# A change to a kernel

A Trainium2 kernel in raw Bass. Each change is traced through the code before it is run; then its result is given, and at the end why.

## The inputs

The reference program's inputs, by name, type and shape:

~~~text
x: float32 [4, 512, 512]
ctx_1024: float32 [4, 512, 256]
L0_attn_Wq: float32 [512, 512]
L0_attn_Wk: float32 [512, 512]
L0_attn_Wv: float32 [512, 512]
L0_attn_Wo: float32 [512, 512]
L0_attn_splat_positions: float32 [16, 8, 32]
L0_attn_splat_directions: float32 [16, 8, 32]
L0_attn_splat_log_scales: float32 [16, 8]
L0_attn_splat_log_amplitudes: float32 [16, 8]
L0_attn_directional_strength: float32 []
L0_attn_gsa_strength: float32 []
L0_xattn_in_proj_w: float32 [512, 256]
L0_xattn_conv_w: float32 [512, 4]
L0_xattn_conv_b: float32 [512]
L0_xattn_x_proj_w: float32 [48, 512]
L0_xattn_dt_proj_w: float32 [512, 16]
L0_xattn_dt_proj_b: float32 [512]
L0_xattn_A_log: float32 [512, 16]
L0_xattn_D: float32 [512]
L0_ffn_w_gate_up: float32 [4096, 512]
L0_ffn_w_proj: float32 [512, 2048]
~~~

## The kernel

This version passes the check below. Parts that the changes do not touch are left out, as marked.

~~~python
from contextlib import ExitStack
import concourse.bass as bass
from concourse import mybir
F32 = mybir.dt.float32
F32R = mybir.dt.float32r
BF16 = mybir.dt.bfloat16
F16 = mybir.dt.float16
ALU = mybir.AluOpType
ACT = mybir.ActivationFunctionType
AX_X = mybir.AxisListType.X
P = 128
B, S, H = 4, 512, 512
NH, D, NS = 16, 32, 8
DM, DI, DS, DR, DC = 256, 512, 16, 16, 4
HID = 4 * H
GS = 64
KT = H // P
KC = DM // P
NG = NH * D // P
HG = P // D
NT = HID // P
NQ = 3 * KT * P // GS
# ... lines 23 to 27 left out
F_RING = 3
def decoder_layer(nc, x, ctx_in, Wq, Wk, Wv, Wo, pos, dirs, log_scales, log_amps, dir_strength,
                  gsa_strength, in_proj, conv_w, conv_b, x_proj, dt_proj, dt_bias, A_log, D_skip,
                  w_gu, w_proj, out):
    with ExitStack() as stack:
        def sb(name, shape, dt=F32):
            return stack.enter_context(nc.sbuf_tensor(name, shape, dt))
        def sem(name):
            return stack.enter_context(nc.semaphore(name))
# ... lines 37 to 43 left out
        ps = stack.enter_context(nc.psum_tensor("ps", [P, 8, 512], F32))
        W = sb("W", [P, 4, KT, H])
        inT = sb("inT", [P, KC, DI])
        xpT = sb("xpT", [P, KT, P])
        dtT = sb("dtT", [P, DI])
        ident = sb("ident", [P, P])
        identb = sb("identb", [P, P], BF16)
# ... lines 51 to 60 left out
        POSSQ, NPD, NINV, AMP, DIRS, ONEMD, BL, ONEMB = range(8)
# ... lines 62 to 65 left out
        dA = sb("dA", [P, 2, 2, S])
        ST = sb("ST", [P, 2, 2, S])
# ... lines 68 to 70 left out
        X1 = sb("X1", [P, KT, H])
# ... lines 72 to 77 left out
        PT = sb("PT", [P, 2, HG, S])
        QKP = PT[:, 1, :, :].bitcast(F32R)
        U = PT[:, 0, :, :]
# ... lines 81 to 88 left out
        RD = sb("RD", [P, S])
        XD = sb("XD", [P, S])
        GU = sb("GU", [P, 2, KT, 2 * P], BF16)
        WP = sb("WP", [P, 2, H], F32R)
# ... lines 93 to 95 left out
        RS = sb("RS", [P, KT])
        KSUM = sb("KSUM", [P, 2])
        spare = sb("spare", [P, 1])
        s_par, s_const, s_consta, s_setup_pe = sem("s_par"), sem("s_const"), sem("s_consta"), sem("s_setup_pe")
# ... lines 100 to 108 stand in the diff
        s_gsa, s_dist, s_pj2, s_perp, s_gexp, s_gdir, s_aff = (sem(n) for n in (
            "s_gsa", "s_dist", "s_pj2", "s_perp", "s_gexp", "s_gdir", "s_aff"))
        s_kat, s_ka, s_kv, s_kvm, s_den, s_rden, s_num = (sem(n) for n in (
            "s_kat", "s_ka", "s_kv", "s_kvm", "s_den", "s_rden", "s_num"))
        s_lnd, s_wrd, s_lnden, s_qr0 = sem("s_lnd"), sem("s_wrd"), sem("s_lnden"), sem("s_qr0")
        s_stack = [sem(f"s_stack{i}") for i in range(2)]
        s_xs, s_mx, s_tm, s_br, s_brd = (sem(n) for n in ("s_xs", "s_mx", "s_tm", "s_br", "s_brd"))
        s_s, s_exp, s_pv, s_rd, s_nrm, s_at = (sem(n) for n in ("s_s", "s_exp", "s_pv", "s_rd", "s_nrm", "s_at"))
        s_op, s_r1, s_st, s_mv, s_ve, s_rs, s_lnx = (sem(n) for n in (
            "s_op", "s_r1", "s_st", "s_mv", "s_ve", "s_rs", "s_lnx"))
        s_z, s_gate, s_yt, s_r2, s_x2t, s_xh, s_xl = (sem(n) for n in (
            "s_z", "s_gate", "s_yt", "s_r2", "s_x2t", "s_xh", "s_xl"))
        s_gu = [sem(f"s_gu{i}") for i in range(2)]
        s_wp = [sem(f"s_wp{i}") for i in range(2)]
        s_gp, s_up, s_sg, s_h, s_hh, s_hl, s_sq, s_acc, s_dn = (sem(n) for n in (
            "s_gp", "s_up", "s_sg", "s_h", "s_hh", "s_hl", "s_sq", "s_acc", "s_dn"))
        s_rms, s_ms, s_inv, s_r3, s_out = (sem(n) for n in ("s_rms", "s_ms", "s_inv", "s_r3", "s_out"))
        s_cn, s_ct, s_ctc, s_ip, s_xp, s_cv, s_u = (sem(n) for n in (
            "s_cn", "s_ct", "s_ctc", "s_ip", "s_xp", "s_cv", "s_u"))
        s_xd, s_xdc, s_bcw, s_dt, s_abs, s_rel, s_spe, s_ln, s_dl, s_du, s_ya = (sem(n) for n in (
            "s_xd", "s_xdc", "s_bcw", "s_dt", "s_abs", "s_rel", "s_spe", "s_ln", "s_dl", "s_du", "s_ya"))
        s_bc = [sem(f"s_bc{i}") for i in range(2)]
        s_dA, s_dBu, s_scan, s_prod, s_yacc = (sem(n) for n in ("s_dA", "s_dBu", "s_scan", "s_prod", "s_yacc"))
        in_nat = XA[:, 0:2, :].rearrange("p a s -> p (a s)").rearrange("p (e d) -> p e d", d=DM)
        xp_nat = XA[:, 2, :]
        dt_nat = XA[:, 3, 0:KT * DR].rearrange("p (e r) -> p e r", r=DR)
        sp_pos, sp_dir, sp_tmp = (RD[:, 256 + i * D:256 + (i + 1) * D] for i in range(3))
# ... lines 136 to 165 stand in the diff
        early, late = all_halves[:HALVES_EARLY], all_halves[HALVES_EARLY:]
        EARLY_FROM = NT + 1 - HALVES_EARLY
        PROJ_PLACES = (*range(4, 13), 14)
        def tile_halves(t):
# ... lines 170 to 194 left out
        FILL_BANKS = (0, 2, 1, 0, 2, 1, 0, 1, 6, 7, 0, 1, 6, 7, 6, 7)
        GU_USES = NT // 2
        @block.sync
        def _(sp):
            def load_small():
# ... lines 200 to 215 left out
                ):
                    sp.dma_start(dst, src, allow_slow_non_contiguous=True).then_inc(s_par, 16)
                    n += 1
                assert n == N_PAR
            def load_x(b):
                since(sp, s_r1, KT * b)
                sp.dma_start(XIN[:, :, :], x[b].rearrange("(r p) c -> p r c", p=P)).then_inc(s_x, 16)
            def load_ctx(bb):
                since(sp, s_ct, KC * bb)
                sp.dma_start(CN[:, :, :], ctx_in[bb].rearrange("(r p) c -> p r c", p=P)).then_inc(s_cn, 16)
            def load_bc(bb, n):
                if type(bb) is not int or bb > 0 or n >= 2:
                    sp.wait_ge(s_prod, half(bb, n - 2, 1) + 1)
                sp.wait_ge(s_bcw, 16 * bb + 16)
                rows = bc_rows[bb].rearrange("(z n) s -> z n s", z=2)[:, n, :]
                sp.dma_start(BC[:, n % 2, :, :], rows.partition_broadcast(P)).then_inc(s_bc[n % 2], 16)
            def store_bc(bb):
                sp.wait_ge(s_xdc, bb + 1)
                sp.dma_start(bc_rows[bb], XD[DR:DR + 2 * DS, :]).then_inc(s_bcw, 16)
            def load_stack(b, j):
                i = j % 2
                if j >= 2:
                    sp.wait_ge(s_s, 2 * KT * NG * b + 2 * KT * (j - 1))
                else:
                    sp.wait_ge(s_part[j], 32 * KT * b + 64)
                for r, (zq, zk) in enumerate(((0, 0), (0, 1), (1, 0))):
                    for z, dst, part in ((0, QS[i], zq), (1, KS[i], zk)):
                        src = qk_parts[b, z, part, P * j:P * j + P, :].rearrange("(h p) s -> p h s", p=D)
                        sp.dma_start(dst[D * r:D * r + D, :, :].bitcast(F32), src).then_inc(s_stack[i], 16)
# ... lines 245 to 248 left out
            def attention_phase(b, last=False):
# ... lines 250 to 254 left out
                for u, (j, z) in enumerate(UNITS):
                    sp.wait_ge(s_hi, 2 * NG * b + u + 1)
                    sp.dma_start(qk_parts[b, z, 0, P * j:P * j + P, :], QKP[:, u % 2, :].bitcast(F32)).then_inc(s_part[u % 2], 16)
                    sp.wait_ge(s_lo, 2 * NG * b + u + 1)
                    sp.dma_start(qk_parts[b, z, 1, P * j:P * j + P, :], QKP[:, 2 + u % 2, :].bitcast(F32)).then_inc(s_part[u % 2], 16)
# ... lines 260 to 267 left out
            def ffn_phase(b, last):
                for t in range(NT):
                    if t >= 2:
                        sp.wait_ge(s_up, NT * b + t - 1)
                    sp.dma_start(GU[:, t % 2, :, :].rearrange("p k c -> p (k c)"), gu_tiles[t]).then_inc(s_gu[t % 2], 16)
                    if t >= 2:
                        sp.wait_ge(s_dn, NT * b + t - 1)
                    sp.dma_start(WP[:, t % 2, :].bitcast(F32), proj_tiles[t]).then_inc(s_wp[t % 2], 16)
# ... lines 276 to 281 left out
                        load_next_bc(b + 1, tile_halves(t))
                if not last:
                    load_next_bc(b + 1, tile_halves(NT))
                for rt in range(KT):
# ... lines 286 to 292 stand in the diff
                sp.dma_start(w[:, 2, :, :], w_proj.rearrange("(k p) c -> p k c", p=P)[:, :, bass.ds(t * P, P)]).then_inc(s_wt[a], 16)
            def store_weights(t):
                sp.wait_ge(s_wev, 2 * t + 1)
                sp.dma_start(gu_tiles[t], GUo[:, :]).then_inc(s_wst[0], 16)
                sp.wait_ge(s_wev, 2 * t + 2)
                sp.dma_start(proj_tiles[t], WPo.bitcast(F32)).then_inc(s_wst[1], 16)
# ... lines 299 to 302 left out
            for m, w in enumerate((Wq, Wk, Wv, Wo)):
                sp.dma_start(W[:, m, :, :], w.rearrange("(k p) n -> p k n", p=P)).then_inc(s_W, 16)
            sp.wait_ge(s_setup, SETUP_AMP)
            sp.dma_start(amp_bounce, lamp[0:NH, :]).then_inc(s_bounce, 16)
            sp.wait_ge(s_bounce, 16)
            sp.dma_start(par[:, AMP:AMP + 1], amp_bounce.rearrange("h (n o) -> (h n) o", o=1)).then_inc(s_bounce, 16)
            def weight_pair(i, last):
                for a in range(2):
                    t = 2 * i + a
                    if not last:
                        load_weights(t + 2, a)
                    if type(t) is not int or t > 0:
                        store_weights(t - 1)
            weight_pair(0, False)
# ... lines 317 to 328 left out
            for s in s_wst:
                sp.wait_ge(s, 16 * NT)
# ... lines 331 to 336 left out
            sp.wait_ge(s_out, 16 * KT * B)
        @block.gpsimd
        def _(pool):
            def dBu(bb, n, a):
# ... lines 341 to 345 left out
                nc.gpsimd.tensor_tensor(ST[:, a, :, :], DU[:, 2 * a:2 * a + 2, :],
                                        BC[:, n % 2, 0:1, :].broadcast_to((P, 2, S)), ALU.mult).then_inc(s_dBu, 1)
# ... lines 348 to 351 left out
            def add_y(bb, n, a):
# ... lines 353 to 359 left out
                nc.gpsimd.tensor_tensor(ya, ya, ST[:, a, :, :], ALU.add).then_inc(s_yacc, 1)
            def attention_phase(b):
# ... lines 362 to 368 left out
                def low_part(u):
# ... lines 370 to 372 left out
                    nc.gpsimd.tensor_tensor(QKP[:, 2 + u % 2, :], PT[:, 0, u % 2, :], QKP[:, u % 2, :].bitcast(F32),
                                            ALU.subtract).then_inc(s_lo, 1)
# ... lines 375 to 381 left out
                for z in range(2):
                    pool.wait_ge(s_dist, 2 * b + z + 1)
                    pool.wait_ge(s_pj2, 2 * b + z + 1)
                    nc.gpsimd.tensor_tensor(X1[:, 2 * z + 1, :], X1[:, 2 * z, :], X1[:, 2 * z + 1, :], ALU.subtract).then_inc(s_perp, 1)
# ... lines 386 to 391 left out
            def ffn_phase(b, last):
                rstd(b, 1)
                for t in range(NT):
# ... lines 395 to 400 left out
                    dst = RD[:, :] if t == 0 else SQ
# ... lines 402 to 405 left out
                    else:
                        nc.gpsimd.tensor_tensor(RD[:, :], RD[:, :], SQ, ALU.add).then_inc(s_acc, 1)
# ... lines 408 to 414 left out
            def link(ins):
                made[0] += 1
                ins.then_inc(s_pool, 1)
                pool.wait_ge(s_pool, made[0])
            for buf in (xpT[:, :, :], dtT[:, :], ident[:, :], ones_bd[:, :], pos_bd[:, :, :], dir_bd[:, :, :]):
                link(nc.gpsimd.memset(buf, 0.0))
# ... lines 421 to 426 stand in the diff
                link(nc.gpsimd.memset(ones_bd[D * h:D * h + D, NS * h:NS * h + NS], 1.0))
            link(nc.gpsimd.affine_select(out=ident[:, :], in_=ident[:, :], compare_op=ALU.not_equal, fill=1.0, base=0,
                                         pattern=[[-1, P]], channel_multiplier=1))
            link(nc.gpsimd.affine_select(out=head_mask[:, :, :], in_=head_mask[:, :, :], compare_op=ALU.is_ge, fill=0.0,
                                         base=0, pattern=[[-NS, NH], [0, D]], channel_multiplier=1))
# ... lines 432 to 457 stand in the diff
                attention_phase(b)
                ffn_phase(b, False)
            attention_phase(B - 1)
            ffn_phase(B - 1, True)
        @block.scalar
        def _(act):
            def exp_dA(bb, n, a):
                g = half(bb, n, a)
                act.wait_ge(s_dl, bb + 1)
                if type(bb) is not int or bb > 0 or n > 0:
                    act.wait_ge(s_scan, g - 1)
                for e in range(2):
                    last = nc.scalar.activation(dA[:, a, e, 1:S], DL[:, 2 * a + e, 1:S], ACT.Exp,
                                                scale=Aneg[:, 2 * a + e, n:n + 1])
                last.then_inc(s_dA, 1)
            def prep_context(bb):
                for k in range(KC):
                    act.wait_ge(s_ct, KC * bb + k + 1)
                    nc.scalar.copy(CT[:, k, :], ps[:, 4 + k, :]).then_inc(s_ctc, 1)
            def prep_in(bb, e):
                act.wait_ge(s_ip, KT * bb + e + 1)
                bank = ps[:, 4 + (2 + e) % 4, :]
                nc.scalar.copy(XP[:, e, :], bank).then_inc(s_xp, 1)
                nc.scalar.activation(U[:, e, :], bank, ACT.Identity, bias=chan[:, 0, e:e + 1],
                                     scale=convw[:, e, DC - 1:DC]).then_inc(s_xp, 1)
            def prep_u(bb, e):
                act.wait_ge(s_cv, 3 * KT * bb + 3 * (e + 1))
                nc.scalar.activation(U[:, e, :], U[:, e, :], ACT.Silu).then_inc(s_u, 1)
# ... lines 486 to 492 stand in the diff
                    since(act, s_dA, 2 * DS * bb)
                nc.scalar.activation(DL[:, e, :], dt_bank(bb, e), ACT.Abs, bias=chan[:, 1, e:e + 1]).then_inc(s_abs, 1)
            def softplus_exp(bb):
                act.wait_ge(s_abs, KT * bb + KT)
                nc.scalar.activation(DL[:, :, :], DL[:, :, :], ACT.Exp, scale=-1.0).then_inc(s_spe, 1)
# ... lines 498 to 500 left out
            def prep_skip(bb, e):
                act.wait_ge(s_u, KT * bb + e + 1)
                nc.scalar.activation(YA[:, e, :], U[:, e, :], ACT.Copy, scale=chan[:, 2, e:e + 1]).then_inc(s_ya, 1)
            def bias_row(b, j):
                act.wait_ge(s_tm, NG * b + j + 1)
                since(act, s_brd, 16 * NG * b + 16 * j)
# ... lines 507 to 509 left out
            def splat_exps(b):
                for z in range(2):
                    act.wait_ge(s_perp, 2 * b + z + 1)
                    nc.scalar.activation(X1[:, 2 * z, :], X1[:, 2 * z, :], ACT.Exp, scale=par[:, NINV:NINV + 1])
                    nc.scalar.activation(X1[:, 2 * z + 1, :], X1[:, 2 * z + 1, :], ACT.Exp,
                                         scale=par[:, NINV:NINV + 1]).then_inc(s_gexp, 1)
# ... lines 516 to 518 left out
            def inverse_start(b, j):
                act.wait_ge(s_pv, KT * NG * b + KT * (j + 1))
                nc.scalar.activation(RD[:, :], ps[:, 7, :], ACT.Ln).then_inc(s_lnd, 1)
                act.wait_ge(s_lnd, NG * b + j + 1)
                nc.scalar.activation(RD[:, :], RD[:, :], ACT.Exp, scale=-1.0).then_inc(s_rd, 1)
            def x_transposed(b):
                for r in range(KT):
                    act.wait_ge(s_fill, 4 * KT * b + r + 1)
                    nc.scalar.copy(XA[:, r, :], ps[:, FILL_BANKS[r], :]).then_inc(s_ev, 1)
            def attention_phase(b):
                first = type(b) is int and b == 0
                load_exp_ln()
                for r in range(2 * KT):
                    if r >= KT:
                        act.wait_ge(s_fill, 4 * KT * b + r + 1)
                        nc.scalar.copy(V[:, r - KT, :], ps[:, FILL_BANKS[r], :]).then_inc(s_ev, 1)
                    for n, a in fill_halves(r, first):
                        exp_dA(b, n, a)
                for u in range(2 * NG):
                    bank = ps[:, FILL_BANKS[2 * KT + u], :]
# ... lines 539 to 543 left out
                    nc.scalar.square(PT[:, 0, 2 + u % 2, :], bank).then_inc(s_q32, 1)
                    if u >= 2:
                        act.wait_ge(s_part[u % 2], 32 * KT * b + 32 * (u // 2))
                    nc.scalar.copy(QKP[:, u % 2, :], bank).then_inc(s_hi, 1)
# ... lines 548 to 557 left out
                for j in range(NG):
# ... lines 559 to 561 left out
                    if j == 1:
                        act.wait_ge(s_kat, b + 1)
                        nc.scalar.copy(QAK[:, 2, :], ps[:, 1, :]).then_inc(s_ka, 1)
                    for kt in range(KT):
# ... lines 566 to 569 left out
                        for p in range(2):
# ... lines 571 to 579 left out
                            nc.scalar.activation(PT[:, kt % 2, 2 * p:2 * p + 2, :], ps[:, 2 + 2 * p:4 + 2 * p, :],
                                                 ACT.Exp, scale=SCALE).then_inc(s_exp, 1)
                        if j == 0 and kt == 0:
                            splat_exps(b)
                        if j == NG - 1 and kt == 0:
                            act.wait_ge(s_den, b + 1)
                            nc.scalar.activation(X1[:, 2, :], ps[:, 0, :], ACT.Ln, bias=par[:, EPS:EPS + 1]).then_inc(s_lnden, 1)
                            act.wait_ge(s_lnden, b + 1)
                            nc.scalar.activation(X1[:, 2, :], X1[:, 2, :], ACT.Exp, scale=-1.0).then_inc(s_rden, 1)
# ... lines 589 to 591 left out
            def ffn_phase(b, last):
                if not last:
                    prep_context(b + 1)
                for i, r in enumerate(ROWS1):
                    act.wait_ge(s_lnx, 3 * KT * b + i + 1)
                    nc.scalar.activation(V[:, r, :], X1[:, r, :], ACT.Silu).then_inc(s_z, 1)
# ... lines 598 to 604 left out
                for t in range(NT + 1):
                    if t > 0:
# ... lines 607 to 609 left out
                        nc.scalar.copy(HL[:, (t - 1) % 2, :], HT[:, (t - 1) % 2, :]).then_inc(s_hh, 1)
                    if t < NT:
# ... lines 612 to 614 left out
                        nc.scalar.activation(SG[:, t % 2, :], ps[:, (2 * t) % F_RING, :], ACT.Silu).then_inc(s_sg, 1)
# ... lines 616 to 643 left out
            nc.scalar.activation(par[:, 9:10], par[:, 9:10], ACT.Exp, scale=-1.0)
            nc.scalar.activation(par[:, 10:11], par[:, 10:11], ACT.Exp, scale=-1.0).then_inc(s_setup_act, 1)
# ... lines 646 to 648 left out
            nc.scalar.activation(gsc[:, 4:6], gsc[:, 2:4], ACT.Sqrt).then_inc(s_setup_act, 1)
            act.wait_ge(s_setup_pe, 3)
            nc.scalar.copy(inT[:, 0, :], ps[:, 0, :])
            nc.scalar.copy(inT[:, 1, :], ps[:, 1, :])
# ... lines 653 to 685 stand in the diff
                prep_u(0, e)
            with act.Fori(3, NT // 2 - 3) as i:
                weight_pair(i, False)
            prep_xd(0)
            weight_pair(NT // 2 - 3, False)
            for e in range(KT):
                prep_abs(0, e)
            softplus_exp(0)
            softplus_ln(0)
            for e in range(KT):
# ... lines 696 to 702 stand in the diff
            with act.Fori(1, B - 1) as b:
                attention_phase(b)
                ffn_phase(b, False)
            attention_phase(B - 1)
            ffn_phase(B - 1, True)
        @block.vector
        def _(dve):
            def scan_half(bb, n, a):
# ... lines 711 to 715 left out
                nc.vector.tensor_tensor_scan(flat, dA[:, a, :, :].rearrange("p e s -> p (e s)"), flat, 0.0,
                                             ALU.mult, ALU.add).then_inc(s_scan, 1)
                dve.wait_ge(s_scan, g + 1)
                nc.vector.tensor_tensor(st, st, BC[:, n % 2, 1:2, :].broadcast_to((P, 2, S)), ALU.mult).then_inc(s_prod, 1)
            def add_y(bb, n, a):
# ... lines 721 to 726 left out
                nc.vector.tensor_tensor(ya, ya, st, ALU.add).then_inc(s_yacc, 1)
            def conv(bb, e):
                for k in range(DC - 2, -1, -1):
                    s = DC - 1 - k
                    n = 3 * KT * bb + 3 * e + s - 1
                    dve.wait_ge(s_xp, 2 * KT * bb + 2 * (e + 1))
                    since(dve, s_cv, n)
                    nc.vector.scalar_tensor_tensor(out=U[:, e, s:S], in0=XP[:, e, 0:S - s], scalar=convw[:, e, k:k + 1],
                                                   in1=U[:, e, s:S], op0=ALU.mult, op1=ALU.add).then_inc(s_cv, 1)
            def relu_dt(bb, e):
                dve.wait_ge(s_abs, KT * bb + e + 1)
                nc.vector.tensor_scalar(DU[:, e, :], dt_bank(bb, e), chan[:, 1, e:e + 1], 0.0, ALU.add, ALU.max).then_inc(s_rel, 1)
            def softplus_end(bb):
                dve.wait_ge(s_ln, bb + 1)
                dve.wait_ge(s_rel, KT * bb + KT)
                nc.vector.tensor_tensor(DL[:, :, :], DL[:, :, :], DU[:, :, :], ALU.add).then_inc(s_dl, 1)
                dve.wait_ge(s_dl, bb + 1)
                dve.wait_ge(s_u, KT * bb + KT)
                nc.vector.tensor_tensor(DU[:, :, :], DL[:, :, :], U, ALU.mult).then_inc(s_du, 1)
            def layernorm(b, k, add, split=None):
                base = 3 * KT * b + KT * k
                rows = ROWS1 if k == 0 else range(KT)
                for i in range(KT + 1):
                    if i < KT:
# ... lines 751 to 753 left out
                        nc.vector.bn_stats(BST[:, r, :], X1[:, r, :]).then_inc(s_st, 1)
# ... lines 755 to 758 left out
                        nc.vector.tensor_scalar(VE[:, r:r + 1], MV[:, r, 1:2], LN_EPS, None, ALU.add).then_inc(s_ve, 1)
                    if i > 0:
                        r = rows[i - 1]
                        dve.wait_ge(s_rs, base + i)
                        nc.vector.tensor_scalar(X1[:, r, :], X1[:, r, :], MV[:, r, 0:1], RS[:, r:r + 1],
                                                ALU.subtract, ALU.mult).then_inc(s_lnx, 1)
                    if i > 1 and split:
                        split(i - 2)
            def max_tiles(b, j, lo, hi):
                for i in range(lo, hi):
# ... lines 769 to 771 left out
                    nc.vector.tensor_reduce(MX[:, j % 2, qt, h:h + 1], ps[:, n % 2, :], AX_X, ALU.max).then_inc(s_mx, 1)
            def normalise(b, j):
# ... lines 774 to 776 left out
                nc.vector.scalar_tensor_tensor(out=vr, in0=ps[:, 6, :], scalar=par[:, NONEMB:NONEMB + 1],
                                               in1=RD[:, :], op0=ALU.mult, op1=ALU.mult).then_inc(s_nrm, 1)
                dve.wait_ge(s_nrm, NG * b + j + 1)
                nc.vector.scalar_tensor_tensor(out=XA[:, j, :], in0=dr, scalar=2.0, in1=vr,
                                               op0=ALU.subtract, op1=ALU.mult).then_inc(s_wrd, 1)
# ... lines 782 to 817 left out
            def attention_phase(b):
# ... lines 819 to 858 left out
                def add(r):
# ... lines 860 to 862 left out
            def ffn_phase(b, last):
# ... lines 864 to 880 left out
                for t in range(NT + 1):
                    if t > 0:
                        dve.wait_ge(s_hh, NT * b + t)
                        nc.vector.tensor_tensor(HL[:, 2 + (t - 1) % 2, :], HT[:, (t - 1) % 2, :],
                                                HL[:, (t - 1) % 2, :].bitcast(F32), ALU.subtract).then_inc(s_hl, 1)
# ... lines 886 to 906 left out
                nc.vector.tensor_scalar(VE[:, :], ps[:, 3, 0:KT], 1.0 / HID, RMS_EPS, ALU.mult, ALU.add).then_inc(s_ms, 1)
                dve.wait_ge(s_inv, b + 1)
                dve.wait_ge(s_dn, NT * (b + 1))
                def add_ffn(r):
                    nc.vector.scalar_tensor_tensor(out=X1[:, r, :], in0=ps[:, 4 + r, :], scalar=RS[:, r:r + 1],
                                                   in1=X1[:, r, :], op0=ALU.mult, op1=ALU.add).then_inc(s_r3, 1)
                layernorm(b, 2, add_ffn)
            chain = [0]
            def link(ins):
                chain[0] += 1
                ins.then_inc(s_setup, 1)
                dve.wait_ge(s_setup, chain[0])
# ... lines 919 to 939 left out
            link(nc.vector.reduce_sum(par[:, POSSQ:POSSQ + 1], sp_tmp, AX_X))
            link(nc.vector.tensor_tensor(sp_tmp, sp_pos, sp_dir, ALU.mult))
            link(nc.vector.reduce_sum(gsc[:, 6:7], sp_tmp, AX_X))
# ... lines 943 to 947 left out
            link(nc.vector.tensor_scalar(par[:, 9:11], par[:, 9:11], 1.0, None, ALU.add))
            link(nc.vector.reciprocal(par[:, 9:11], par[:, 9:11]))
            link(nc.vector.tensor_copy(par[:, DIRS:DIRS + 1], par[:, 9:10]))
            link(nc.vector.tensor_scalar(par[:, ONEMD:ONEMD + 1], par[:, 9:10], -1.0, 1.0, ALU.mult, ALU.add))
            link(nc.vector.tensor_scalar(par[:, BL:BL + 1], par[:, 10:11], 0.1, 0.05, ALU.mult, ALU.min))
            link(nc.vector.tensor_scalar(par[:, ONEMB:ONEMB + 1], par[:, BL:BL + 1], -1.0, 1.0, ALU.mult, ALU.add))
# ... lines 954 to 958 left out
            dve.wait_ge(s_setup_pe, 5)
            dve.wait_ge(s_const, 2)
            for h in range(HG):
                view = lambda bank: ps[0:D, bank, 0:P].rearrange("d (j h n) -> d j h n", j=NG, h=HG)[:, :, h, :]
# ... lines 963 to 990 stand in the diff
                conv(0, e)
            weight_pair(2, False)
            with dve.Fori(3, NT // 2 - 3) as i:
                weight_pair(i, False)
            weight_pair(NT // 2 - 3, False)
            for e in range(KT):
                relu_dt(0, e)
            weight_pair(NT // 2 - 2, False)
            softplus_end(0)
            weight_pair(NT // 2 - 1, True)
            attention_phase(0)
            ffn_phase(0, False)
            with dve.Fori(1, B - 1) as b:
# ... lines 1004 to 1008 left out
        def _(pe):
            mm = nc.tensor.matmul
            def prep_context(bb):
                pe.wait_ge(s_cn, 16 * bb + 16)
                for k in range(KC):
                    for r in range(KT):
                        last = nc.tensor.transpose(ps[:, 4 + k, r * P:(r + 1) * P], CN[:, r, k * P:(k + 1) * P], ident[:, :])
                    last.then_inc(s_ct, 1)
            def prep_in(bb, e):
                if e == 0:
                    pe.wait_ge(s_ctc, KC * bb + KC)
                for k in range(KC):
                    last = mm(ps[:, 4 + (2 + e) % 4, :], inT[:, k, e * P:(e + 1) * P], CT[:, k, :],
                              start=(k == 0), stop=(k == KC - 1))
                last.then_inc(s_ip, 1)
# ... lines 1024 to 1036 stand in the diff
                if lo == 0 and hi > 0:
                    pe.wait_ge(s_stack[i], 96 * (2 * b + j // 2 + 1))
                if lo == 0 and hi > 0 and j == 0:
                    pe.wait_ge(s_hi, 2 * NG * b + 4)
                for m in range(lo, hi):
# ... lines 1042 to 1045 left out
                    if j > 0 and m == 0:
                        since(pe, s_br, NG * b + j)
                    if j == 2 and m == 1:
                        pe.wait_ge(s_ka, b + 1)
                    mm(ps[:, n % 2, :], QS[i][0:3 * D, h, qt * P:(qt + 1) * P], KS[i][0:3 * D, h, :],
                       start=True, stop=True).then_inc(s_xs, 1)
            def transpose_max(b, j):
                pe.wait_ge(s_mx, 16 * NG * b + 16 * (j + 1))
                for qt in range(KT):
                    last = nc.tensor.transpose(ps[0:HG, 0, qt * P:(qt + 1) * P], MX[:, j % 2, qt, :], ident[:, :])
                last.then_inc(s_tm, 1)
            def values(b, j, kt, bank):
                if bank == 6:
# ... lines 1059 to 1067 left out
            def splat_products(b, pair):
                pe.wait_ge(s_q32, 2 * NG * b + 2 * pair + 2)
# ... lines 1070 to 1100 left out
            def attention_phase(b, last_batch=False):
                for r in range(KT, 4 * KT):
                    bank = ps[:, FILL_BANKS[r], :]
# ... lines 1104 to 1195 left out
            def ffn_phase(b, last_batch):
# ... lines 1197 to 1211 left out
                for t in range(NT + 1):
# ... lines 1213 to 1226 left out
                    if t == 1 and not last_batch:
                        pe.wait_ge(s_xp, 2 * KT * (b + 2))
# ... lines 1229 to 1232 left out
                    if not last_batch:
                        if t == 3:
                            prep_xd(b + 1)
                        if t in (4, 5):
                            prep_dt(b + 1, 2 * (t - 4) + 1)
                pe.wait_ge(s_acc, NT * (b + 1))
                if not last_batch:
                    pe.wait_ge(s_rel, KT * (b + 2))
                for r in range(KT):
                    last = mm(ps[:, 3, r:r + 1], RD[:, r * P:(r + 1) * P], ones[:, 0:1], start=True, stop=True)
# ... lines 1243 to 1245 left out
            for k in range(KC):
                for e in range(KT):
                    last = nc.tensor.transpose(ps[:, k, e * P:(e + 1) * P], in_nat[:, e, k * P:(k + 1) * P], ident[:, :])
            last.then_inc(s_setup_pe, 1)
            n_rows = DR + 2 * DS
            for e in range(KT):
                last = nc.tensor.transpose(ps[:, 2, e * P:e * P + n_rows], xp_nat[0:n_rows, e * P:(e + 1) * P], ident[0:n_rows, 0:n_rows])
            last.then_inc(s_setup_pe, 1)
            for e in range(KT):
                last = nc.tensor.transpose(ps[0:DR, 3, e * P:(e + 1) * P], dt_nat[:, e, :], ident[:, :])
            last.then_inc(s_setup_pe, 1)
            pe.wait_ge(s_setup, SETUP_SPLAT)
            nc.tensor.transpose(ps[0:D, 4, 0:P], sp_pos, ident[:, :]).then_inc(s_setup_pe, 1)
            nc.tensor.transpose(ps[0:D, 5, 0:P], sp_dir, ident[:, :]).then_inc(s_setup_pe, 1)
            pe.wait_ge(s_consta, 2)
# ... lines 1261 to 1288 stand in the diff
            pe.wait_ge(s_wev, 2 * NT)
            x_transposed(0)
            attention_phase(0)
            ffn_phase(0, False)
            with pe.Fori(1, B - 1) as b:
# ... lines 1294 to 1318 left out
~~~

## The check

Each version is built for the chip and then run in the instruction-level simulator with its race detector on. The run must end, and the outputs must be finite and agree with the reference within bounds. A version can fail by a data race, a semaphore race, a deadlock, NaN or inf, wrong values, a read of memory that it has not written, or a refusal by the build. The simulator fills memory that was never written with NaN and refuses most reads of bytes that still belong to an earlier tile.

## Change 1, to the kernel above

~~~diff
--- before.py
+++ after.py
@@ -100,9 +100,9 @@
         s_setup, s_setup_act, s_pool, s_W = sem("s_setup"), sem("s_setup_act"), sem("s_pool"), sem("s_W")
         s_bounce = sem("s_bounce")
         s_wt = [sem(f"s_wt{i}") for i in range(2)]
-        s_wabs, s_wsign, s_wb, s_wscale, s_wmask, s_wss, s_wq, s_wdiff = (sem(n) for n in (
-            "s_wabs", "s_wsign", "s_wb", "s_wscale", "s_wmask", "s_wss", "s_wq", "s_wdiff"))
-        s_qr, s_wtr, s_wev = sem("s_qr"), sem("s_wtr"), sem("s_wev")
+        s_wabs, s_wsign, s_wsum, s_wscale, s_wfloor, s_wdiff, s_wmask, s_wq, s_wval = (sem(n) for n in (
+            "s_wabs", "s_wsign", "s_wsum", "s_wscale", "s_wfloor", "s_wdiff", "s_wmask", "s_wq", "s_wval"))
+        s_wtr, s_wev = sem("s_wtr"), sem("s_wev")
         s_wst = [sem(f"s_wst{i}") for i in range(2)]
         s_x, s_fill, s_ev, s_q32, s_hi, s_lo = (sem(n) for n in ("s_x", "s_fill", "s_ev", "s_q32", "s_hi", "s_lo"))
         s_part = [sem(f"s_part{i}") for i in range(2)]
@@ -136,30 +136,25 @@
         lamp = RD[:, 352:352 + NS]
         gsc = RD[:, 360:376]
         wt = [buf[:, :, :, :].rearrange("p a e s -> p (a e s)")[:, 0:NQ * GS] for buf in (dA, ST)]
-        x1b = X1[:, :, :].rearrange("p k s -> p (k s)").bitcast(BF16)
         xab = XA[:, :, :].rearrange("p k s -> p (k s)").bitcast(BF16)
         QW = NQ * GS
-        wb = [x1b[:, i * QW:(i + 1) * QW] for i in range(2)]
         wab = [xab[:, i * QW:(i + 1) * QW] for i in range(2)]
         vb = V[:, :, :].rearrange("p k s -> p (k s)").bitcast(BF16)
         wsg = [vb[:, i * QW:(i + 1) * QW] for i in range(2)]
         qakb = QAK[:, :, :].rearrange("p k s -> p (k s)").bitcast(BF16)
-        wq_ = [qakb[:, i * QW:(i + 1) * QW] for i in range(2)]
-        wsum = [RD[:, 32 * i:32 * i + NQ] for i in range(2)]
-        wscb = [RD[:, 64 + 32 * i:96 + 32 * i].bitcast(BF16)[:, 0:NQ] for i in range(2)]
-        wth = [RD[:, 128 + 32 * i:128 + 32 * i + NQ] for i in range(2)]
+        wsc = [qakb[:, i * QW:(i + 1) * QW] for i in range(2)]
+        wdf = GU[:, :, :, :].rearrange("p i k c -> p (i k c)")[:, 0:QW]
+        group_ones = RD[:, 0:P // 2].bitcast(BF16)
         GUo = sb("GUo", [P, KT * 2 * P], BF16)
         WPo = KS[1][:, 0, :]
-        def groups(ap):
-            return ap.rearrange("p (g s) -> p g s", s=GS)
-        def wide(ap):
-            return ap.unsqueeze(2).broadcast_to((P, NQ, GS))
         def since(engine, semaphore, count):
             if type(count) is not int or count > 0:
                 engine.wait_ge(semaphore, count)
         block = stack.enter_context(nc.Block())
         def dt_bank(bb, e):
-            return ps[:, 4 + e if type(bb) is int and bb == 0 else F_RING, :]
+            return ps[:, 6 + e % 2 if type(bb) is int and bb == 0 else F_RING, :]
+        def xd_bank(bb):
+            return ps[:, 6 if type(bb) is int and bb == 0 else F_RING, :]
         def half(bb, n, a):
             return 2 * DS * bb + 2 * n + a
         all_halves = [(n, a) for n in range(DS) for a in range(2)]
@@ -286,7 +281,7 @@
                     sp.wait_ge(s_lnx, 3 * KT * b + 2 * KT + rt + 1)
                     sp.dma_start(out[b, rt * P:(rt + 1) * P, :], X1[:, rt, :]).then_inc(s_out, 16)
             def load_weights(t, a):
-                since(sp, s_wb, t - 1)
+                since(sp, s_wtr, 3 * (t - 1))
                 w = wt[a].rearrange("p (m k c) -> p m k c", m=3, k=KT)
                 for m in range(2):
                     sp.dma_start(wt[a][:, m * H:(m + 1) * H], w_gu[bass.ds(t * P + m * HID, P), :]).then_inc(s_wt[a], 16)
@@ -421,6 +416,9 @@
             link(nc.gpsimd.memset(ones[:, :], 1.0))
             link(nc.gpsimd.memset(head_mask[:, :, :], 1.0))
             link(nc.gpsimd.memset(mhalf[:, :], -0.5))
+            link(nc.gpsimd.memset(group_ones, 0.0))
+            for i in range(P // GS):
+                link(nc.gpsimd.memset(group_ones[GS * i:GS * i + GS, GS * i:GS * i + GS], 1.0))
             for i in range(2):
                 link(nc.gpsimd.memset(KS[i][3 * D:3 * D + 1, :, :].bitcast(F32), 1.0))
             for h in range(HG):
@@ -432,26 +430,6 @@
             nc.gpsimd.affine_select(out=head_mask[:, :, :], in_=head_mask[:, :, :], compare_op=ALU.is_ge, fill=0.0,
                                     base=NS - 1, pattern=[[NS, NH], [0, D]], channel_multiplier=-1).then_inc(s_const, 1)
             nc.gpsimd.tensor_copy(identb[:, :], ident[:, :]).then_inc(s_const, 1)
-            def scale_signs(t, a):
-                pool.wait_ge(s_wscale, 3 * t + 2)
-                pool.wait_ge(s_wsign, t + 1)
-                nc.gpsimd.tensor_tensor(groups(wsg[a]), groups(wsg[a]), wide(wscb[a]), ALU.mult).then_inc(s_wss, 1)
-            def weight_pair(i, last):
-                for a in range(2):
-                    t = 2 * i + a
-                    if a == 0 or not last:
-                        scale_signs(t + 1, 1 - a)
-                    pool.wait_ge(s_wdiff, t + 1)
-                    nc.gpsimd.tensor_tensor(wq_[a], wb[a], wq_[a], ALU.add).then_inc(s_qr, 1)
-            scale_signs(0, 0)
-            for i in range(3):
-                weight_pair(i, False)
-            with pool.Fori(3, NT // 2 - 3) as i:
-                weight_pair(i, False)
-            weight_pair(NT // 2 - 3, False)
-            weight_pair(NT // 2 - 2, False)
-            weight_pair(NT // 2 - 1, True)
-            nc.gpsimd.memset(dA[:, :, :, 0:1], 0.0)
             attention_phase(0)
             ffn_phase(0, False)
             with pool.Fori(1, B - 1) as b:
@@ -486,7 +464,7 @@
             def prep_xd(bb):
                 act.wait_ge(s_xd, bb + 1)
                 since(act, s_bcw, 16 * bb)
-                nc.scalar.copy(XD[:, :], ps[:, F_RING, :]).then_inc(s_xdc, 1)
+                nc.scalar.copy(XD[:, :], xd_bank(bb)).then_inc(s_xdc, 1)
             def prep_abs(bb, e):
                 act.wait_ge(s_dt, KT * bb + e + 1)
                 if e == 0 and (type(bb) is not int or bb > 0):
@@ -653,33 +631,34 @@
             act.wait_ge(s_const, 2)
             nc.scalar.copy(xpT[:, :, 0:DR + 2 * DS], ps[:, 2, :].rearrange("p (k c) -> p k c", k=KT)[:, :, 0:DR + 2 * DS])
             nc.scalar.copy(dtT[0:DR, :], ps[0:DR, 3, :]).then_inc(s_consta, 1)
-            def round_weights(t, a, pair):
-                act.wait_ge(s_wt[a], 48 * pair + 48)
-                since(act, s_wmask, t - 1)
-                nc.scalar.activation(wab[a], wt[a], ACT.Abs).then_inc(s_wabs, 1)
-                since(act, s_wq, t - 1)
-                nc.scalar.sign(wsg[a], wt[a]).then_inc(s_wsign, 1)
-                since(act, s_qr, t - 1)
-                nc.scalar.copy(wb[a], wt[a]).then_inc(s_wb, 1)
-            def weights_out(t, a):
-                act.wait_ge(s_wtr, t + 1)
-                since(act, s_wst[0], 16 * t)
-                src = ps[:, a, :].bitcast(BF16).rearrange("p (m k c) -> p k m c", m=2, k=KT)
-                nc.scalar.copy(GUo[:, :].rearrange("p (k m c) -> p k m c", m=2, k=KT), src).then_inc(s_wev, 1)
-                since(act, s_wst[1], 16 * t)
-                nc.scalar.copy(WPo, ps[:, 2, :].bitcast(BF16)[:, 0:H]).then_inc(s_wev, 1)
+            def weight_unit(t, a, u):
+                act.wait_ge(s_wtr, 3 * t + u + 1)
+                if u == 0:
+                    since(act, s_wev, 2 * (t - 1))
+                if u < 2:
+                    view = lambda buf: buf[a][:, 0:2 * H].rearrange("p (k m c) -> p m k c", m=2, k=KT)[:, u]
+                else:
+                    view = lambda buf: buf[a][:, 2 * H:3 * H].rearrange("p (k c) -> p k c", k=KT)
+                bank = ps[:, u, :].rearrange("p (k c) -> p k c", k=KT)
+                nc.scalar.activation(view(wab), bank, ACT.Abs).then_inc(s_wabs, 1)
+                nc.scalar.sign(view(wsg), bank).then_inc(s_wsign, 1)
+            def group_scales(t, a):
+                act.wait_ge(s_wsum, t + 1)
+                nc.scalar.activation(wsc[a], ps[:, 3:6, :].rearrange("p k s -> p (k s)"), ACT.Copy,
+                                     scale=1.0 / GS).then_inc(s_wscale, 1)
             def weight_pair(i, last):
                 for a in range(2):
                     t = 2 * i + a
+                    weight_unit(t, a, 1)
+                    weight_unit(t, a, 2)
                     if a == 0 or not last:
-                        round_weights(t + 1, 1 - a, i + a)
-                    if type(t) is not int or t > 0:
-                        weights_out(t - 1, 1 - a)
-            round_weights(0, 0, 0)
+                        weight_unit(t + 1, 1 - a, 0)
+                    group_scales(t, a)
             prep_context(0)
-            weight_pair(0, False)
             for e in range(KT):
                 prep_in(0, e)
+            weight_unit(0, 0, 0)
+            weight_pair(0, False)
             weight_pair(1, False)
             weight_pair(2, False)
             for e in range(KT):
@@ -696,7 +675,6 @@
                 prep_skip(0, e)
             weight_pair(NT // 2 - 2, False)
             weight_pair(NT // 2 - 1, True)
-            weights_out(NT - 1, 1)
             x_transposed(0)
             attention_phase(0)
             ffn_phase(0, False)
@@ -963,28 +941,28 @@
                 nc.vector.tensor_scalar(pos_bd[D * h:D * h + D, :, NS * h:NS * h + NS], view(4), -2.0, None, ALU.mult)
                 last = nc.vector.tensor_copy(dir_bd[D * h:D * h + D, :, NS * h:NS * h + NS], view(5))
             last.then_inc(s_consta, 1)
-            def group_scales(t, a):
-                dve.wait_ge(s_wabs, t + 1)
-                nc.vector.tensor_reduce(wsum[a], groups(wab[a]), AX_X, ALU.add).then_inc(s_wscale, 1)
-                dve.wait_ge(s_wscale, 3 * t + 1)
-                nc.vector.tensor_scalar(wscb[a], wsum[a], 1.0 / GS, 1e-8, ALU.mult, ALU.max).then_inc(s_wscale, 1)
-                dve.wait_ge(s_wscale, 3 * t + 2)
-                nc.vector.tensor_scalar(wth[a], wscb[a], 0.5 + 2.0 ** -9, None, ALU.mult).then_inc(s_wscale, 1)
+            def weight_tile(t, a):
+                dve.wait_ge(s_wscale, t + 1)
+                nc.vector.tensor_scalar(wsc[a], wsc[a], 1e-8, None, ALU.max).then_inc(s_wfloor, 1)
+                dve.wait_ge(s_wfloor, t + 1)
+                dve.wait_ge(s_wabs, 3 * t + 3)
+                nc.vector.tensor_tensor(wdf, wsc[a], wab[a], ALU.subtract).then_inc(s_wdiff, 1)
+                dve.wait_ge(s_wdiff, t + 1)
+                nc.vector.tensor_tensor(wsc[a], wdf, wab[a], ALU.is_lt).then_inc(s_wmask, 1)
+                dve.wait_ge(s_wmask, t + 1)
+                dve.wait_ge(s_wsum, t + 1)
+                nc.vector.tensor_tensor(wab[a], wab[a], wdf, ALU.add).then_inc(s_wval, 1)
+                dve.wait_ge(s_wsign, 3 * t + 3)
+                nc.vector.tensor_tensor(wsg[a], wsg[a], wsc[a], ALU.mult).then_inc(s_wq, 1)
+                dve.wait_ge(s_wval, t + 1)
+                dve.wait_ge(s_wq, t + 1)
+                since(dve, s_wst[0], 16 * t)
+                nc.vector.tensor_tensor(GUo[:, :], wab[a][:, 0:2 * H], wsg[a][:, 0:2 * H], ALU.mult).then_inc(s_wev, 1)
+                since(dve, s_wst[1], 16 * t)
+                nc.vector.tensor_tensor(WPo, wab[a][:, 2 * H:3 * H], wsg[a][:, 2 * H:3 * H], ALU.mult).then_inc(s_wev, 1)
             def weight_pair(i, last):
                 for a in range(2):
-                    t = 2 * i + a
-                    if a == 0 or not last:
-                        group_scales(t + 1, 1 - a)
-                    since(dve, s_wtr, t - 1)
-                    dve.wait_ge(s_wscale, 3 * t + 3)
-                    nc.vector.tensor_tensor(groups(wq_[a]), groups(wab[a]), wide(wth[a]), ALU.is_gt).then_inc(s_wmask, 1)
-                    dve.wait_ge(s_wmask, t + 1)
-                    dve.wait_ge(s_wss, t + 1)
-                    nc.vector.tensor_tensor(wq_[a], wq_[a], wsg[a], ALU.mult).then_inc(s_wq, 1)
-                    dve.wait_ge(s_wq, t + 1)
-                    dve.wait_ge(s_wb, t + 1)
-                    nc.vector.tensor_tensor(wq_[a], wq_[a], wb[a], ALU.subtract).then_inc(s_wdiff, 1)
-            group_scales(0, 0)
+                    weight_tile(2 * i + a, a)
             weight_pair(0, False)
             weight_pair(1, False)
             for e in range(KT):
@@ -1024,13 +1002,16 @@
             def prep_xd(bb):
                 pe.wait_ge(s_u, KT * bb + KT)
                 for e in range(KT):
-                    last = mm(ps[:, F_RING, :], xpT[:, e, :], U[:, e, :], start=(e == 0), stop=(e == KT - 1))
+                    last = mm(xd_bank(bb), xpT[:, e, :], U[:, e, :], start=(e == 0), stop=(e == KT - 1))
                 last.then_inc(s_xd, 1)
             def prep_dt(bb, e):
                 pe.wait_ge(s_xdc, bb + 1)
                 if type(bb) is not int or bb > 0:
                     pe.wait_ge(s_abs, KT * bb + e)
                     pe.wait_ge(s_rel, KT * bb + e)
+                elif e >= 2:
+                    pe.wait_ge(s_abs, e - 1)
+                    pe.wait_ge(s_rel, e - 1)
                 mm(dt_bank(bb, e), dtT[:, e * P:(e + 1) * P], XD[:, :], start=True, stop=True).then_inc(s_dt, 1)
             def max_scores(b, j, lo, hi):
                 i = j % 2
@@ -1261,28 +1242,41 @@
             prep_context(0)
             for e in range(KT):
                 prep_in(0, e)
+            def weight_unit(t, a, pair, u):
+                if u == 0:
+                    pe.wait_ge(s_wt[a], 48 * pair + 48)
+                since(pe, s_wsign, 3 * t + u - 2)
+                for k in range(KT):
+                    last = nc.tensor.transpose(ps[:, u, k * P:(k + 1) * P], wt[a][:, u * H + k * P:u * H + (k + 1) * P],
+                                               ident[:, :])
+                last.then_inc(s_wtr, 1)
+            def group_sums(t, a):
+                pe.wait_ge(s_wabs, 3 * t + 3)
+                since(pe, s_wscale, t)
+                for n in range(3):
+                    last = mm(ps[:, 3 + n, :], group_ones, wab[a][:, n * H:(n + 1) * H], start=True, stop=True)
+                last.then_inc(s_wsum, 1)
             def weight_pair(i, last):
                 for a in range(2):
                     t = 2 * i + a
-                    pe.wait_ge(s_qr, t + 1)
-                    since(pe, s_wev, 2 * t)
-                    gu_ps = ps[:, a, :].bitcast(BF16)
-                    pj_ps = ps[:, 2, :].bitcast(BF16)
-                    for c in range(2 * KT):
-                        nc.tensor.transpose(gu_ps[:, c * P:(c + 1) * P], wq_[a][:, c * P:(c + 1) * P], identb[:, :])
-                    for c in range(KT):
-                        last = nc.tensor.transpose(pj_ps[:, c * P:(c + 1) * P],
-                                                   wq_[a][:, (2 * KT + c) * P:(2 * KT + c + 1) * P], identb[:, :])
-                    last.then_inc(s_wtr, 1)
+                    weight_unit(t, a, i, 1)
+                    weight_unit(t, a, i, 2)
+                    if a == 0 or not last:
+                        weight_unit(t + 1, 1 - a, i + a, 0)
+                    group_sums(t, a)
+            weight_unit(0, 0, 0, 0)
+            pe.wait_ge(s_xp, 2 * KT)
             weight_pair(0, False)
             weight_pair(1, False)
             weight_pair(2, False)
             prep_xd(0)
             with pe.Fori(3, NT // 2 - 3) as i:
                 weight_pair(i, False)
-            for e in range(KT):
+            for e in range(2):
                 prep_dt(0, e)
             weight_pair(NT // 2 - 3, False)
+            for e in range(2, KT):
+                prep_dt(0, e)
             weight_pair(NT // 2 - 2, False)
             weight_pair(NT // 2 - 1, True)
             pe.wait_ge(s_W, 64)
~~~

### Trace

1. Hunks in order.
- Semaphores: `s_wb`, `s_wss`, `s_qr` go; `s_wsum`, `s_wfloor`, `s_wval` come.
- Views: `wb`, `wq_`, `wsum`, `wscb`, `wth` go. `wsc` lies in QAK, `wdf` in GU, `group_ones` in RD[:, 0:64]. `dt_bank` for batch 0 becomes banks 6 and 7; `xd_bank` is 6.
- SP: `load_weights` waits on `s_wtr`.
- Pool: memsets for `group_ones` are added. The whole weight loop is removed, and with it `nc.gpsimd.memset(dA[:, :, :, 0:1], 0.0)`.
- ACT: `xd_bank`; `weight_unit` and `group_scales` replace rounding and output.
- DVE: `weight_tile` replaces the scale and mask chain.
- PE: new `prep_xd` and `prep_dt` banks and waits; fp32 transposes in banks 0 to 2, group sums in banks 3 to 5.

2. Sizes. NQ = 3·4·128/64 = 24, so QW = 24·64 = 1536. `wdf` takes 1536 of GU's 2·4·256 = 2048 bf16. `wsc` takes 3072 bf16; the printed code indexes QAK up to `QAK[:, 2, :]`, and three rows of 512 fp32 give 3072. `group_ones` is 64 fp32 = 128 bf16 columns, below `sp_pos` at 256 and `gsc` at 360. No overlap shows.

3. Does `load_weights(t, a)` overwrite a tile in use? It waits `s_wtr >= 3*(t - 1)`. For t = 2 that is 3, the three units of tile 0; for t = 31 it is 90, all of tile 29. PE is the only reader of `wt` now, so the wait closes this.

4. Banks 0 to 2. PE waits `s_wsign >= 3t+u-2` before unit 3t+u. Unit 3 (t=1, u=0) needs 1, which is unit 0. Unit 95 needs 93, which is unit 92. The sign follows the Abs on ACT, whose queue the Trainium skill's PSUM page calls strict FIFO, so both reads are over. Closed.

5. Banks 3 to 5. `group_sums(t)` waits `s_wscale >= t`, the ACT read of tile t-1. The last prior users of banks 4 and 5 are `prep_in`, covered by `pe.wait_ge(s_xp, 2 * KT)`. Each matmul writes 512 fp32 columns, one bank, with start and stop. The operands are both bf16.

6. `wab`, `wsg`, `wsc` reuse. ACT's unit 0 of tile t waits `s_wev >= 2*(t-1)`; for t = 2 that is 2, both outputs of tile 0, after which nothing reads that slot. DVE updates `wab` in place only after `s_wsum >= t+1`, so the PE read is over. `wdf` has one slot, but its reader is waited on by `s_wval >= t+1` before tile t+1 starts. Every DVE read of an earlier DVE result has its wait: `s_wfloor`, `s_wdiff`, `s_wmask`, `s_wval`, `s_wq`.

7. Is there a cycle? For tile t: PE transposes units 1 and 2, then unit 0 of t+1, then sums. ACT evacuates in the same order, its unit 0 of t+1 needing `s_wev >= 2t`, that is tile t-1 on DVE. DVE's tile t-1 needs `s_wscale >= t` from ACT's previous step. The chain goes backwards in t. Stores are also one tile behind: `GUo` for tile t needs `s_wst[0] >= 16t`, and SP stores tile t-1 in its trip t after a load gated on tile t-1's transposes. No cycle.

8. Banks 6 and 7. `xd_bank(0)` is 6; `prep_dt(0, 0)` waits `s_xdc >= 1`, the copy out of 6. For e = 2 the waits are `s_abs >= 1`, `s_rel >= 1`; for e = 3 both are 2. ACT runs `prep_abs` for all e and DVE `relu_dt` for all e after pair 13, and PE issues e = 2, 3 after pair 13 as well. ACT's e = 2 needs `s_dt >= 3`, which needs DVE's e = 0, which needs only ACT's e = 0. This proceeds.

9. Meaning of the arithmetic. A transposed block puts the input column on partitions, so a group of 64 becomes a partition half and `group_ones` sums it. The mask is `wdf < |w|`, so |w| above about half the scale. The old threshold was `0.5 + 2.0 ** -9`; a thin band of weights may flip. Whether the bounds admit that does not show, and it stays a doubt.

10. What followed the removed Pool block? First, `dA[:, :, :, 0:1]`. The only visible writer of `dA` after the weights is `exp_dA`: `nc.scalar.activation(dA[:, a, e, 1:S], DL[:, 2 * a + e, 1:S], ...)`, which starts at column 1. The reader is `nc.vector.tensor_tensor_scan(flat, dA[:, a, :, :].rearrange("p e s -> p (e s)"), flat, 0.0, ...)`, over all 1024 columns. Column 0 of e = 1 must be zero so that the recurrence restarts at the second channel block.

11. Does some other write leave zero there? No added line of the diff names dA's column 0, and left-out lines are unchanged; the weights dirty these columns, so the zero had to be written after them, as the removed line did. `wt[0]` is the flat dA cut to columns 0 to 1535. Flat offsets of the zero columns are 0, 512, 1024 and 1536 (a·1024 + e·512). Columns 0, 512 and 1024 are left with weights of tile 30. Column 1536, dA[:, 1, 1, 0], lies one past the view, and no printed line writes it.

12. Trips. Half (n=0, a=0): at e = 0 the initial 0.0 times a finite weight is 0, harmless; at e = 1, s = 0 the state is weight·(last state of e = 0) + ST, a finite wrong carry. Half (n=0, a=1): at e = 1, s = 0 the factor is column 1536, which nothing has written and which holds the NaN fill. The wrong states of half (n=0, a=0) multiply BC and go through `add_y` into YA, and then onward. The fault repeats for each n.

13. Second consequence: Pool enters `attention_phase(0)` with no weight waits. `dBu` writes `ST`, which is `wt[1]`, while PE may still read tile 31. DVE reaches `softplus_end(0)` after pair 14, before tile 31. `dBu` also needs BC data, and where SP issues the first `load_bc` against `wait_ge(s, 16 * NT)`, and the waits of `dBu` itself, are left out. A race is possible, not shown.

14. Weighing. The weight pipeline's own waits hold. The lost zeroing of dA is certain on every schedule: the second half scan of batch 0 reads the column that nothing has written, soon after the merely wrong first half. The read is of never-written bytes, and the memory holds NaN. The ST race ranks below, then wrong values. Forecast: failure with NaN.

Verdict before the run: it produces NaN or inf (chance of passing: 4 in 100).

### Result

The version failed with a data race.

~~~text
RaceCondition: Single-core race (core 0)
WRITE(ST) without proper synchronization with prior op READ(ST) which is PE instruction #265, but this WRITE is only synchronized with PE instructions through #256.
Prior Instruction I-7342 :  PE Matmult wait:S[s_wsign]>=43 out=[dt.float32@ps_set:[[4096, 128], [1, 128]]] in=[dt.float32@ident_set:[[128, 128], [1, 128]], dt.float32@ST_set:[[2048, 128], [1, 128]]] start_tensor_calc=True stop_tensor_calc=True is_transpose=True tile_size=(128, 128) tile_position=(0, 0) 
Current Instruction I-1127 :  PL TensorTensor wait:S[s_bc0]>=16 out=[dt.float32@ST_set:[[2048, 128], [1, 1024]]] in=[dt.float32@DU_set:[[2048, 128], [1, 1024]], dt.float32@BC_set:[[2048, 128], [0, 2], [1, 512]]] op=AluOpType.mult  update:S[s_dBu]++1
~~~

## Why change 1 failed

Another version passed the same check. Against the failing version:

~~~diff
--- before.py
+++ after.py
@@ -430,6 +430,8 @@
             nc.gpsimd.affine_select(out=head_mask[:, :, :], in_=head_mask[:, :, :], compare_op=ALU.is_ge, fill=0.0,
                                     base=NS - 1, pattern=[[NS, NH], [0, D]], channel_multiplier=-1).then_inc(s_const, 1)
             nc.gpsimd.tensor_copy(identb[:, :], ident[:, :]).then_inc(s_const, 1)
+            pool.wait_ge(s_wtr, 3 * NT)
+            nc.gpsimd.memset(dA[:, :, :, 0:1], 0.0)
             attention_phase(0)
             ffn_phase(0, False)
             with pool.Fori(1, B - 1) as b:
~~~

The rule comes from the message and the overview skill page: engines run independently, and an unordered write beside a read is a hazard.

`wt` is built over `dA` and `ST`. In the changed code PE reads it: `nc.tensor.transpose(ps[:, u, k * P:(k + 1) * P], wt[a]...`. With NT = 2048/128 = 16, the prior instruction's wait of 43 gives 3t + u − 2 = 43, so t = 15, u = 0, a = 1: the last tile, in `ST`. The other party is `dBu`, writing `ST[:, a, :, :]`; it carries the `s_bc0` wait, likely n = 0.

The removed Pool block held `pool.wait_ge(s_wdiff, t + 1)`. At t = 15 that followed `dve.wait_ge(s_wb, t + 1)`, hence ACT's last read of `wt`. Now Pool enters `attention_phase(0)` with no wait of the weight phase. DVE issues `softplus_end(0)`, which yields DU, after pair 6 (tile 13), so DU does not order tile 15.

In the repair `pool.wait_ge(s_wtr, 3 * NT)` requires 48, all sixteen tiles' units. It cures the race; the memset beside it restores dA's zero column.

A chip could be harmed: no wait orders Pool's write after PE's last transposes, so, depending on timing, Pool may overwrite weights that PE has yet to transpose. Not run.

The trace in hindsight. Step 14 ranked wrongly. It put NaN first and left the race of step 13 as "possible, not shown". The printed scan takes `flat`, step 12's state with ST in it, so the value `dBu` writes comes before the scan that reads the unwritten column. The checker needs only a missing order, whichever timing occurs. Step 13 should have followed `softplus_end(0)` and the lost `s_wdiff` wait through and ranked the race above the NaN.

NT was never computed. It is 16, so step 3's last tile is 15, not 31; step 4's last unit is 47, needing 45, not 95 and 93; step 8's pair 13 is pair 5; step 11's tile 30 is 14; step 13's pair 14 is 6 and tile 31 is 15. The arguments survive the recount. Step 7 misnames SP's gate: in trip t, `load_weights(t + 2, a)` waits for `s_wtr` to reach 3(t + 1), which is tile t's transposes, not tile t-1's. Those transposes do not need DVE's tile t, so there is still no cycle.

The dA column fault of steps 10 to 12 is in the printed code; its effect was not run. The passing version has the memset, so lacks it.

To carry over. When an engine's whole loop is removed, list each wait it held and the buffer reuse that wait protected, then check that engine's next write to the shared buffer. Rank an unordered write before a wrong value that needs that write's result.
